# Widening the node-feature table into `xe` through SBUF during the histogram stage

A Trainium2 kernel in raw Bass, reviewed for correctness before it was run.

## The reference

~~~python
import numpy as np
import jax
import jax.numpy as jnp
def _softmax(x, axis=-1):
    return jax.nn.softmax(x, axis=axis)
def _gelu(x):
    return jax.nn.gelu(x, approximate=True)
def _silu(x):
    return jax.nn.silu(x)
def _sigmoid(x):
    return jax.nn.sigmoid(x)
def _layernorm(x, axis=-1, eps=1e-05):
    m = jnp.mean(x, axis=axis, keepdims=True)
    v = jnp.var(x, axis=axis, keepdims=True)
    return (x - m) / jnp.sqrt(v + eps)
def _scatter_add(tgt, idx, src, axis=0):
    return tgt.at[idx].add(src)
def _segment_sum(src, seg, n):
    return jax.ops.segment_sum(src, seg, n)
kernel_name = 'mk_gnn_resnorm_d4_gnn_r64_1dfcb5'
def setup_inputs(seed: int=0):
    np.random.seed(seed)
    _w = jnp.asarray
    def _rec_inputs():
        import jax
        import jax.numpy as jnp
        _gk = jax.random.key(seed)
        x = -0.000202 + 1 * jax.random.normal(jax.random.fold_in(_gk, 1), (100000, 64), jnp.float32)
        src = jax.random.randint(jax.random.fold_in(_gk, 2), (50000,), 0, 100000, jnp.int32)
        dst = jax.random.randint(jax.random.fold_in(_gk, 3), (50000,), 0, 100000, jnp.int32)
        _o = jnp.argsort(dst, stable=True)
        src = src[_o]
        dst = dst[_o]
        edge_type_200 = jax.random.randint(jax.random.fold_in(_gk, 12), (50000,), 0, 200, jnp.int32)
        edge_weight = jax.random.uniform(jax.random.fold_in(_gk, 13), (50000,), jnp.float32, 0.0, 1)
        return (x, src, dst, edge_type_200, edge_weight)
    x, src, dst, edge_type_200, edge_weight = _rec_inputs()
    def _L0_gnn_setup():
        import jax, jax.numpy as jnp
        import numpy as np
        N_ENTITIES = 100000
        N_EDGES = 500000
        N_RELATIONS = 200
        DIM = 64
        HEADS = 4
        POW_ITER = 5
        ALPHA = 0.1
        LEAKY_SLOPE = 0.01
        EPS = 1e-16
        def _segment_softmax(scores, seg_ids, num_segments):
            m = jax.ops.segment_max(scores, seg_ids, num_segments=num_segments)
            e = jnp.exp(scores - m[seg_ids])
            denom = jax.ops.segment_sum(e, seg_ids, num_segments=num_segments)
            return e / (denom[seg_ids] + EPS)
        key = jax.random.key(seed)
        ks = jax.random.split(key, 11)
        scale = 0.1
        return {'entity_embed': jax.random.normal(ks[0], (N_ENTITIES, DIM), jnp.float32), 'relation_embed': jax.random.normal(ks[1], (N_RELATIONS, DIM), jnp.float32), 'W_h': jax.random.normal(ks[2], (DIM, HEADS * DIM), jnp.float32) * scale, 'W_t': jax.random.normal(ks[3], (DIM, HEADS * DIM), jnp.float32) * scale, 'W_r': jax.random.normal(ks[4], (DIM, HEADS * DIM), jnp.float32) * scale, 'att_h': jax.random.normal(ks[5], (HEADS, DIM), jnp.float32) * scale, 'att_t': jax.random.normal(ks[6], (HEADS, DIM), jnp.float32) * scale, 'att_r': jax.random.normal(ks[7], (HEADS, DIM), jnp.float32) * scale, 'W_o': jax.random.normal(ks[8], (HEADS * DIM, DIM), jnp.float32) * scale, 'edge_index': jax.random.randint(ks[9], (2, N_EDGES), 0, N_ENTITIES, jnp.int64), 'edge_type': jax.random.randint(ks[10], (N_EDGES,), 0, N_RELATIONS, jnp.int64)}
    _L0_gnn_all = _L0_gnn_setup()
    _L0_gnn_in = {k: v for k, v in _L0_gnn_all.items() if k in ('relation_embed', 'W_h', 'W_t', 'W_r', 'att_h', 'att_t', 'att_r', 'W_o')}
    del _L0_gnn_all
    def _L1_gnn_setup():
        import jax, jax.numpy as jnp
        import numpy as np
        N = 100000
        E = 12500
        D = 64
        NUM_ROUNDS = 4
        EPS = 1e-05
        key = jax.random.key(seed)
        k0, k1, k2 = jax.random.split(key, 3)
        x = jax.random.normal(k0, (N, D), dtype=jnp.float32)
        edge_index = jax.random.randint(k1, (2, E), 0, N, dtype=jnp.int32)
        W = jax.random.normal(k2, (D, D), dtype=jnp.float32) * (1.0 / np.sqrt(D))
        b = jnp.zeros((D,), dtype=jnp.float32)
        gamma = jnp.ones((D,), dtype=jnp.float32)
        beta = jnp.zeros((D,), dtype=jnp.float32)
        return {'x': x, 'edge_index': edge_index, 'W': W, 'b': b, 'gamma': gamma, 'beta': beta, 'num_rounds': NUM_ROUNDS}
    _L1_gnn_all = _L1_gnn_setup()
    _L1_gnn_in = {k: v for k, v in _L1_gnn_all.items() if k in ('W', 'b', 'gamma', 'beta')}
    del _L1_gnn_all
    def _L2_gnn_setup():
        import jax, jax.numpy as jnp
        import numpy as np
        N_NODES = 100000
        N_EDGES_DIR = 12500
        F_IN = 64
        F_OUT = 64
        K = 3
        def _cheb_forward(x, edge_weight, W, bias, edge_index):
            row, col = (edge_index[0], edge_index[1])
            n = x.shape[0]
            deg = jax.ops.segment_sum(edge_weight, row, num_segments=n)
            safe_deg = jnp.where(deg > 0, deg, 1.0)
            dinv = jnp.where(deg > 0, jax.lax.rsqrt(safe_deg), 0.0)
            w = -dinv[row] * edge_weight * dinv[col]
            def prop(t):
                return jax.ops.segment_sum(w[:, None] * t[col], row, num_segments=n)
            Tx0 = x
            out = Tx0 @ W[0]
            Tx1 = prop(Tx0)
            out = out + Tx1 @ W[1]
            for k in range(2, W.shape[0]):
                Tx2 = 2.0 * prop(Tx1) - Tx0
                out = out + Tx2 @ W[k]
                Tx0, Tx1 = (Tx1, Tx2)
            return out + bias
        key = jax.random.key(seed)
        k1, k2, k3, k4, k5 = jax.random.split(key, 5)
        src = jax.random.randint(k1, (N_EDGES_DIR,), 0, N_NODES)
        dst = jax.random.randint(k2, (N_EDGES_DIR,), 0, N_NODES)
        dst = jnp.where(dst == src, (dst + 1) % N_NODES, dst)
        edge_index = jnp.stack([jnp.concatenate([src, dst]), jnp.concatenate([dst, src])])
        edge_weight = jnp.ones((2 * N_EDGES_DIR,), jnp.float32)
        x = jax.random.normal(k3, (N_NODES, F_IN), jnp.float32)
        W = jax.random.normal(k4, (K, F_IN, F_OUT), jnp.float32) * (1.0 / np.sqrt(F_IN * K))
        bias = jax.random.normal(k5, (F_OUT,), jnp.float32) * 0.01
        return {'x': x, 'edge_index': edge_index, 'edge_weight': edge_weight, 'W': W, 'bias': bias}
    _L2_gnn_all = _L2_gnn_setup()
    _L2_gnn_in = {k: v for k, v in _L2_gnn_all.items() if k in ('W', 'bias')}
    del _L2_gnn_all
    def _L3_gnn_setup():
        import jax, jax.numpy as jnp
        import numpy as np
        N = 100000
        E = 25000
        D = 64
        O = 64
        BN_EPS = 1e-05
        key = jax.random.key(seed)
        ks = jax.random.split(key, 8)
        x = jax.random.normal(ks[0], (N, D), dtype=jnp.float32)
        edge_index = jax.random.randint(ks[1], (2, E), 0, N, dtype=jnp.int64)
        s = 1.0 / np.sqrt(D)
        W_lin = jax.random.uniform(ks[2], (D, D), jnp.float32, -s, s)
        b_lin = jax.random.uniform(ks[3], (D,), jnp.float32, -s, s)
        eps = jnp.zeros((1,), jnp.float32)
        W1 = jax.random.uniform(ks[4], (D, D), jnp.float32, -s, s)
        gamma = jnp.ones((D,), jnp.float32)
        beta = jnp.zeros((D,), jnp.float32)
        W2 = jax.random.uniform(ks[5], (O, D), jnp.float32, -s, s)
        return {'x': x, 'edge_index': edge_index, 'W_lin': W_lin, 'b_lin': b_lin, 'eps': eps, 'W1': W1, 'gamma': gamma, 'beta': beta, 'W2': W2}
    _L3_gnn_all = _L3_gnn_setup()
    _L3_gnn_in = {k: v for k, v in _L3_gnn_all.items() if k in ('W_lin', 'b_lin', 'eps', 'W1', 'gamma', 'beta', 'W2')}
    del _L3_gnn_all
    return {'x': x, 'src': src, 'dst': dst, 'edge_type_200': edge_type_200, 'edge_weight': edge_weight, 'L0_gnn_relation_embed': _L0_gnn_in['relation_embed'], 'L0_gnn_W_h': _L0_gnn_in['W_h'], 'L0_gnn_W_t': _L0_gnn_in['W_t'], 'L0_gnn_W_r': _L0_gnn_in['W_r'], 'L0_gnn_att_h': _L0_gnn_in['att_h'], 'L0_gnn_att_t': _L0_gnn_in['att_t'], 'L0_gnn_att_r': _L0_gnn_in['att_r'], 'L0_gnn_W_o': _L0_gnn_in['W_o'], 'L1_gnn_W': _L1_gnn_in['W'], 'L1_gnn_b': _L1_gnn_in['b'], 'L1_gnn_gamma': _L1_gnn_in['gamma'], 'L1_gnn_beta': _L1_gnn_in['beta'], 'L2_gnn_W': _L2_gnn_in['W'], 'L2_gnn_bias': _L2_gnn_in['bias'], 'L3_gnn_W_lin': _L3_gnn_in['W_lin'], 'L3_gnn_b_lin': _L3_gnn_in['b_lin'], 'L3_gnn_eps': _L3_gnn_in['eps'], 'L3_gnn_W1': _L3_gnn_in['W1'], 'L3_gnn_gamma': _L3_gnn_in['gamma'], 'L3_gnn_beta': _L3_gnn_in['beta'], 'L3_gnn_W2': _L3_gnn_in['W2']}
def reference(x, src, dst, edge_type_200, edge_weight, L0_gnn_relation_embed, L0_gnn_W_h, L0_gnn_W_t, L0_gnn_W_r, L0_gnn_att_h, L0_gnn_att_t, L0_gnn_att_r, L0_gnn_W_o, L1_gnn_W, L1_gnn_b, L1_gnn_gamma, L1_gnn_beta, L2_gnn_W, L2_gnn_bias, L3_gnn_W_lin, L3_gnn_b_lin, L3_gnn_eps, L3_gnn_W1, L3_gnn_gamma, L3_gnn_beta, L3_gnn_W2):
    import jax
    import jax.numpy as jnp
    def _L0_gnn_ref(entity_embed, relation_embed, W_h, W_t, W_r, att_h, att_t, att_r, W_o, edge_index, edge_type):
        import jax, jax.numpy as jnp
        import numpy as np
        N_ENTITIES = 100000
        N_EDGES = 500000
        N_RELATIONS = 200
        DIM = 64
        HEADS = 4
        POW_ITER = 5
        ALPHA = 0.1
        LEAKY_SLOPE = 0.01
        EPS = 1e-16
        def _segment_softmax(scores, seg_ids, num_segments):
            m = jax.ops.segment_max(scores, seg_ids, num_segments=num_segments)
            e = jnp.exp(scores - m[seg_ids])
            denom = jax.ops.segment_sum(e, seg_ids, num_segments=num_segments)
            return e / (denom[seg_ids] + EPS)
        head_ids, tail_ids = (edge_index[0], edge_index[1])
        Wh = (entity_embed[head_ids] @ W_h).reshape(-1, HEADS, DIM)
        Wt = (entity_embed[tail_ids] @ W_t).reshape(-1, HEADS, DIM)
        Wr = (relation_embed[edge_type] @ W_r).reshape(-1, HEADS, DIM)
        s_h = jnp.sum(jnp.tanh(Wh) * att_h[None], axis=-1)
        s_t = jnp.sum(jnp.tanh(Wt) * att_t[None], axis=-1)
        s_r = jnp.sum(jnp.tanh(Wr) * att_r[None], axis=-1)
        scores = jax.nn.leaky_relu(s_h + s_t + s_r, negative_slope=LEAKY_SLOPE)
        att = _segment_softmax(scores, head_ids, N_ENTITIES)
        A = (1.0 - ALPHA) * att
        Z0 = entity_embed[:, None, :]
        Z_init = jnp.broadcast_to(Z0, (N_ENTITIES, HEADS, DIM))
        def step(Z, _):
            msgs = A[:, :, None] * Z[tail_ids]
            Z_new = jax.ops.segment_sum(msgs, head_ids, num_segments=N_ENTITIES) + ALPHA * Z0
            return (Z_new, None)
        Z, _ = jax.lax.scan(step, Z_init, None, length=POW_ITER)
        out = Z.reshape(N_ENTITIES, HEADS * DIM) @ W_o
        return out
    def _L1_gnn_ref(x, edge_index, W, b, gamma, beta, num_rounds):
        import jax, jax.numpy as jnp
        import numpy as np
        N = 100000
        E = 12500
        D = 64
        NUM_ROUNDS = 4
        EPS = 1e-05
        n = x.shape[0]
        loops = jnp.arange(n, dtype=edge_index.dtype)
        src = jnp.concatenate([edge_index[0], loops])
        dst = jnp.concatenate([edge_index[1], loops])
        deg = jax.ops.segment_sum(jnp.ones_like(dst, dtype=x.dtype), dst, num_segments=n)
        dis = jnp.where(deg > 0, jax.lax.rsqrt(deg), 0.0)
        norm = dis[src] * dis[dst]
        for _ in range(num_rounds):
            h = x @ W
            msgs = h[src] * norm[:, None]
            agg = jax.ops.segment_sum(msgs, dst, num_segments=n) + b
            mu = agg.mean(axis=-1, keepdims=True)
            var = agg.var(axis=-1, keepdims=True)
            x = (agg - mu) * jax.lax.rsqrt(var + EPS) * gamma + beta
        return x
    def _L2_gnn_ref(x, edge_index, edge_weight, W, bias):
        import jax, jax.numpy as jnp
        import numpy as np
        N_NODES = 100000
        N_EDGES_DIR = 12500
        F_IN = 64
        F_OUT = 64
        K = 3
        def _cheb_forward(x, edge_weight, W, bias, edge_index):
            row, col = (edge_index[0], edge_index[1])
            n = x.shape[0]
            deg = jax.ops.segment_sum(edge_weight, row, num_segments=n)
            safe_deg = jnp.where(deg > 0, deg, 1.0)
            dinv = jnp.where(deg > 0, jax.lax.rsqrt(safe_deg), 0.0)
            w = -dinv[row] * edge_weight * dinv[col]
            def prop(t):
                return jax.ops.segment_sum(w[:, None] * t[col], row, num_segments=n)
            Tx0 = x
            out = Tx0 @ W[0]
            Tx1 = prop(Tx0)
            out = out + Tx1 @ W[1]
            for k in range(2, W.shape[0]):
                Tx2 = 2.0 * prop(Tx1) - Tx0
                out = out + Tx2 @ W[k]
                Tx0, Tx1 = (Tx1, Tx2)
            return out + bias
        return _cheb_forward(x, edge_weight, W, bias, edge_index)
    def _L3_gnn_ref(x, edge_index, W_lin, b_lin, eps, W1, gamma, beta, W2):
        import jax, jax.numpy as jnp
        import numpy as np
        N = 100000
        E = 25000
        D = 64
        O = 64
        BN_EPS = 1e-05
        dst, src = (edge_index[0], edge_index[1])
        h = x @ W_lin.T + b_lin
        message = jax.nn.relu(h[src])
        aggregate = jax.ops.segment_sum(message, dst, num_segments=x.shape[0])
        z = x * (1.0 + eps) + aggregate
        z1 = z @ W1.T
        mean = jnp.mean(z1, axis=0)
        var = jnp.mean((z1 - mean) ** 2, axis=0)
        zn = (z1 - mean) * jax.lax.rsqrt(var + BN_EPS) * gamma + beta
        out = jax.nn.relu(zn) @ W2.T
        return out
    edge_index = jnp.stack([src, dst])
    x = _layernorm(x + _L0_gnn_ref(x, L0_gnn_relation_embed, L0_gnn_W_h, L0_gnn_W_t, L0_gnn_W_r, L0_gnn_att_h, L0_gnn_att_t, L0_gnn_att_r, L0_gnn_W_o, edge_index, edge_type_200), axis=-1)
    x = _layernorm(x + _L1_gnn_ref(x, edge_index, L1_gnn_W, L1_gnn_b, L1_gnn_gamma, L1_gnn_beta, 4), axis=-1)
    x = _layernorm(x + _L2_gnn_ref(x, edge_index, edge_weight, L2_gnn_W, L2_gnn_bias), axis=-1)
    x = _layernorm(x + _L3_gnn_ref(x, edge_index, L3_gnn_W_lin, L3_gnn_b_lin, L3_gnn_eps, L3_gnn_W1, L3_gnn_gamma, L3_gnn_beta, L3_gnn_W2), axis=-1)
    return x
_drawn_inputs = setup_inputs
def setup_inputs(seed=0):
    import zlib
    import numpy as np
    out = dict(_drawn_inputs(seed))
    spreads = {'L1_gnn_b': (0.0, 0.1),
     'L1_gnn_gamma': (1.0, 0.2),
     'L1_gnn_beta': (0.0, 0.1),
     'L3_gnn_gamma': (1.0, 0.2),
     'L3_gnn_beta': (0.0, 0.272)}
    factors = {'L0_gnn_relation_embed': 3.984,
     'L0_gnn_W_h': 6.226,
     'L0_gnn_W_t': 3.755,
     'L0_gnn_W_r': 3.719,
     'L0_gnn_att_h': 6.692,
     'L0_gnn_att_t': 3.852,
     'L0_gnn_att_r': 3.701,
     'L2_gnn_bias': 8.0,
     'L3_gnn_b_lin': 4.049}
    for name, (base, spread) in spreads.items():
        noise = np.random.default_rng([zlib.crc32(name.encode()), seed]).standard_normal(out[name].shape)
        drawn = base * np.exp(spread * noise) if base else spread * noise
        out[name] = jnp.asarray(drawn.astype(out[name].dtype))
    for name, factor in factors.items():
        out[name] = (out[name] * factor).astype(out[name].dtype)
    return out
~~~

## The kernel before

This version passed the check below.

Parts that the change does not touch are left out, as marked.

~~~python
from contextlib import ExitStack, contextmanager
import concourse.bass as bass
from concourse import mybir
P = 128
N = 100000
E = 50000
D = 64
H = 4
R = 200
BLK = 256
NBLK = 392
NP = BLK * NBLK
J = NP // P
TILES = 392
EP = TILES * P
CT = 7
CH = CT * P
PAIRS = TILES // (2 * CT)
Q = 98
BIG = float(1 << 20)
NONE = float(EP)
ALU = mybir.AluOpType
ACT = mybir.ActivationFunctionType
AX = mybir.AxisListType
# ... lines 25 to 61 left out
SPENT = []
@contextmanager
def semaphore(nc, name):
    handle = nc.alloc_semaphore(name=name)
# ... lines 66 to 73 left out
def tensors(nc, ctx):
    t = Tensors()
    def sb(name, shape, dt=F32):
        return ctx.enter_context(nc.sbuf_tensor(name, shape, dt))
    def dram(name, shape, dt=F32):
        return nc.dram_tensor(name, shape, dt).ap()
# ... lines 80 to 92 left out
    t.turned = sb("turned", [Q, 2, 4, BLK])
    t.xe = dram("xe", [NP, D + 1])
    t.in_degree = dram("in_degree", [NP, 1])
    return t
def constants(nc, t):
    with ExitStack() as ctx:
        diff = ctx.enter_context(nc.sbuf_tensor("diff", [P, BLK], I32))
        row = ctx.enter_context(nc.sbuf_tensor("row", [P, NBLK], I32))
        made = ctx.enter_context(semaphore(nc, "iotas_made"))
# ... lines 102 to 116 left out
            nc.vector.tensor_scalar(t.beforea[:, 1, :], diff[:], float(P), None, ALU.is_gt)
def digits(dve, link, key_i, lo, hi, tmp):
    link(dve.tensor_scalar(tmp, key_i, BLK - 1, None, ALU.bitwise_and))
    link(dve.tensor_copy(lo, tmp))
    link(dve.tensor_scalar(tmp, key_i, 8, None, ALU.logical_shift_right))
    link(dve.tensor_copy(hi, tmp))
def histogram(nc, t, x, lo, hi):
    with ExitStack() as ctx:
        def sb(name, shape, dt=F32):
            return ctx.enter_context(nc.sbuf_tensor(name, shape, dt))
        def sem(name):
            return ctx.enter_context(semaphore(nc, name))
        SLOTS = 4
        oh = sb("onehots", [P, SLOTS, 2, BLK + NBLK], F16)
        zeros = sb("hist_zeros", [P, NBLK], F16)
        blank = sb("blank", [P, H * D])
        cnt = sb("counts", [P, 2, 2, NBLK])
        rows = sb("row_sums", [P, 4])
        rowsb = sb("row_sums_b", [P, 4, P])
        incl = sb("inclusive", [P, NBLK])
        node = sb("node_rows", [P, 2, 2, NBLK])
        flag = sb("node_flags", [P, 2, NBLK])
        ps = ctx.enter_context(nc.psum_tensor("hist_ps", [P, 8, 512], F32))
        ready = sem("onehots_ready")
        used = sem("onehots_used")
        zero = sem("hist_zero")
        chain = sem("hist_chain")
        pe = sem("hist_pe")
        stored = sem("hist_stored")
        blank_made, cleared = sem("blank_made"), sem("tables_cleared")
        block = ctx.enter_context(nc.Block())
        @block.scalar
        def _(act):
            for m in range(8):
                rows = slice(m * NP // 8, (m + 1) * NP // 8)
                act.dma_start(t.xe[rows, 0:D], x[rows, :]).then_inc(cleared, 16)
            act.wait_ge(blank_made, 1)
            for tab in (t.edges_a, t.edges_b, t.cheb_rows):
                act.dma_start(tab[EP:EP + P, :], blank[:, 0:tab.shape[1]]).then_inc(cleared, 16)
            act.wait_ge(cleared, 16 * 11)
        @block.vector
        def _(dve):
            nc.vector.memset(zeros[:], 0.0).then_inc(zero, 1)
            nc.vector.memset(blank[:], 0.0).then_inc(blank_made, 1)
            @repeat(dve, TILES // SLOTS)
            def _(i):
                for u in range(SLOTS):
                    wait(dve, used, i * SLOTS + u + 3 - SLOTS)
                    for k in range(2):
                        nc.vector.tensor_scalar(oh[:, u, k, 0:BLK], t.iota[:, 0:BLK],
                                                lo[:, k, bass.ds(i * SLOTS + u, 1)], None, ALU.is_equal)
                        last = nc.vector.tensor_scalar(oh[:, u, k, BLK:], t.iota[:],
                                                       hi[:, k, bass.ds(i * SLOTS + u, 1)], None, ALU.is_equal)
                    last.then_inc(ready, 1)
            dve.wait_ge(used, TILES + 2)
            c = Chain(dve, chain)
            for k in range(2):
                c.link(nc.vector.tensor_copy(cnt[:, k, :, :], ps[:, 2 * k:2 * k + 2, 0:NBLK]))
                c.link(nc.vector.tensor_reduce(rows[:, 2 * k:2 * k + 2], cnt[:, k, :, :], AX.X, ALU.add))
                for m in range(2):
                    c.link(nc.vector.tensor_scalar(rowsb[:, 2 * k + m, :], t.ones[:],
                                                   rows[:, 2 * k + m:2 * k + m + 1], None, ALU.mult))
            for k in range(2):
                dve.wait_ge(pe, 2 * k + 1)
                c.link(nc.vector.tensor_copy(t.base_lo[:, k, :], ps[:, 4, 0:BLK]))
                c.link(nc.vector.tensor_tensor_scan(incl[:], t.ones[:, 0:1].to_broadcast([P, NBLK]), ps[:, 5, 0:NBLK],
                                                    0.0, ALU.mult, ALU.add))
                c.link(nc.vector.tensor_tensor(t.base_hi[:, k, :], incl[:], ps[:, 5, 0:NBLK], ALU.subtract))
                if k == 0:
                    dve.wait_ge(pe, 2)
                    for m in range(2):
                        c.link(nc.vector.tensor_tensor(node[:, 0, m, :], ps[:, 6 + m, 0:NBLK], t.base_hi[:, 0, :], ALU.add))
                        c.link(nc.vector.tensor_scalar(flag[:, m, :], cnt[:, 0, m, :], 0.0, None, ALU.is_gt))
                        c.link(nc.vector.tensor_tensor(node[:, 0, m, :], node[:, 0, m, :], cnt[:, 0, m, :], ALU.add))
# ... lines 191 to 205 left out
            @repeat(pe_, TILES // SLOTS)
            def _(i):
                for u in range(SLOTS):
                    pe_.wait_ge(ready, i * SLOTS + u + 1)
                    for k in range(2):
                        for m in range(2):
                            ins = nc.tensor.matmul(ps[:, 2 * k + m, 0:NBLK], oh[:, u, k, m * P:(m + 1) * P],
                                                   oh[:, u, k, BLK:], start=False, stop=False, skip_group_check=True)
                    ins.then_inc(used, 1)
            for k in range(2):
                pe_.wait_ge(chain, [8, 11][k])
                for m in range(2):
                    nc.tensor.matmul(ps[:, 4, 0:BLK], rowsb[:, 2 * k + m, :], t.beforea[:, m, :], start=m == 0, stop=m == 1)
                for m in range(2):
                    ins = nc.tensor.matmul(ps[:, 5, 0:NBLK], t.ones[:], cnt[:, k, m, :], start=m == 0, stop=m == 1)
                ins.then_inc(pe, 1)
                if k == 0:
                    nc.tensor.matmul(ps[:, 6, 0:NBLK], t.beforef[:], cnt[:, 0, 0, :], start=True, stop=True)
                    nc.tensor.matmul(ps[:, 7, 0:NBLK], t.ones[:], cnt[:, 0, 0, :], start=True, stop=False)
                    nc.tensor.matmul(ps[:, 7, 0:NBLK], t.beforef[:], cnt[:, 0, 1, :], start=False, stop=True).then_inc(pe, 1)
            for k in range(2):
                for g in range(4):
                    pe_.wait_ge(chain, 24 if k == 0 else 24 + g + 1)
                    for m in range(2):
                        src = node[:, 0, m, :] if k == 0 else cnt[:, 1, m, :]
                        ins = nc.tensor.transpose(ps[0:Q, 4 + g, m * P:(m + 1) * P],
                                                  src[:, g * Q:(g + 1) * Q], t.ident[:])
                    ins.then_inc(pe, 1)
        @block.sync
        def _(sp):
            sp.wait_ge(chain, 32)
            sp.dma_start(t.in_degree.rearrange("(g q a) o -> q g (a o)", g=4, q=Q), t.turned[:, 1, :, :]).then_inc(stored, 16)
            sp.wait_ge(stored, 16)
def radix_pass(nc, t, name, pay, dig, width, base, dst, ends=False):
    W = [4, 2]
    with ExitStack() as ctx:
        def sb(n, shape, dt=F32):
            return ctx.enter_context(nc.sbuf_tensor(f"{name}_{n}", shape, dt))
        def sem(n):
            return ctx.enter_context(semaphore(nc, f"{name}_{n}"))
        oh = sb("onehot", [P, 2, 2, width], F16)
        junk = sb("junk", [P, 2, 2, width])
        pos = sb("pos", [P, 2, 2, CT])
        pos_i = sb("pos_i", [P, 2, 2, CT], I32)
        stage = [sb(f"stage{k}", [P, 2, CT, W[k]]) for k in range(2)]
        acc = ctx.enter_context(nc.psum_tensor(f"{name}_acc", [P, 2, 512], F32))
        ready, counted, freed, picked = ([sem(f"{n}{k}") for k in range(2)] for n in
                                         ("onehot_ready", "counted", "onehot_free", "picked"))
        posok = sem("positions_ready")
        staged, passed = sem("staged"), sem("passed")
        sent = [sem("sent0"), sem("sent1")]
        copied = sem("copied")
        block = ctx.enter_context(nc.Block())
        B = 2 * CT
        @block.sync
        def _(sp):
            if ends:
                at = t.xe.rearrange("(g q a) w -> q g a w", g=4, q=Q)
                for g in range(4):
                    sp.dma_start(at[:, g, :, D:D + 1], t.turned[:, 0, g, :].unsqueeze(2), allow_slow_non_contiguous=True).then_inc(copied, 16)
                sp.wait_ge(copied, 64)
# ... lines 267 to 307 left out
        def _(act):
            @repeat(act, PAIRS)
            def _(i):
                for u in range(2):
                    wait(act, sent[u], i * 16 * 2 * CT)
                    for k in range(2):
                        ins = nc.scalar.copy(stage[k][:, u, :, :], pay[k][:, bass.ds(i * B + u * CT, CT), 0:W[k]])
                    ins.then_inc(staged, 1)
        @block.gpsimd
# ... lines 317 to 330 left out
def sort_edges(nc, t, x, src, dst, etype, weight):
    with ExitStack() as ctx:
        def sb(name, shape, dt=F32):
            return ctx.enter_context(nc.sbuf_tensor(name, shape, dt))
# ... lines 335 to 341 left out
        with ExitStack() as c2:
            loaded = c2.enter_context(semaphore(nc, "edges_loaded"))
            chain = c2.enter_context(semaphore(nc, "digit_chain"))
# ... lines 345 to 363 left out
        with ExitStack() as c2:
            loaded = c2.enter_context(semaphore(nc, "by_lo_loaded"))
            chain = c2.enter_context(semaphore(nc, "digit2_chain"))
# ... lines 367 to 380 left out
def add_tensors(nc, ctx, t):
    def sb(name, shape, dt=F32):
        return ctx.enter_context(nc.sbuf_tensor(name, shape, dt))
    def dram(name, shape, dt=F32):
        return nc.dram_tensor(name, shape, dt).ap()
# ... lines 386 to 410 left out
    t.edges_b = dram("edges_b", [EP + P, H * D])
    t.sum0 = dram("sum0", [NP + 512, D + 1])
    t.sum_s = dram("sum_s", [NP + 512, D])
    t.sum_t = dram("sum_t", [NP + 512, D])
    t.cheb_msg = dram("cheb_msg", [TILES // CT, P, CT * D])
    t.cheb_rows = dram("cheb_rows", [EP + P, D])
def segment_scan(nc, t, name, factor, adds, outs, reverse, biggest=False):
    C = len(adds)
# ... lines 419 to 423 left out
    with ExitStack() as ctx:
        ends = ctx.enter_context(nc.sbuf_tensor(f"{name}_ends", [P, 2, C], F32))
        across = ctx.enter_context(nc.sbuf_tensor(f"{name}_across", [C, 4, P], F32))
        into = ctx.enter_context(nc.sbuf_tensor(f"{name}_into", [P, C], F32))
        whole = ctx.enter_context(nc.sbuf_tensor(f"{name}_whole", [P, 1], F32))
        ps = ctx.enter_context(nc.psum_tensor(f"{name}_ps", [P, 3, 512], F32))
        chain = ctx.enter_context(semaphore(nc, f"{name}_chain"))
        turned = ctx.enter_context(semaphore(nc, f"{name}_turned"))
# ... lines 432 to 461 left out
def to_tiles(nc, t, name, rows, outs):
    F = len(rows)
    with ExitStack() as ctx:
        flat = ctx.enter_context(nc.sbuf_tensor(f"{name}_flat", [Q, F, 4, P], F32))
        ps = ctx.enter_context(nc.psum_tensor(f"{name}_ps", [P, 2, 512], F32))
        loaded = ctx.enter_context(semaphore(nc, f"{name}_loaded"))
        turned = ctx.enter_context(semaphore(nc, f"{name}_turned"))
        read = ctx.enter_context(semaphore(nc, f"{name}_read"))
        block = ctx.enter_context(nc.Block())
        @block.sync
        def _(sp):
            for f in range(F):
                sp.dma_start(flat[:, f], rows[f].rearrange("(c q p) -> q c p", c=4, q=Q)).then_inc(loaded, 16)
        @block.tensor
        def _(pe):
# ... lines 477 to 488 left out
def edge_fields(nc, t):
    with ExitStack() as ctx:
        def sb(name, shape, dt=F32):
            return ctx.enter_context(nc.sbuf_tensor(name, shape, dt))
# ... lines 493 to 507 left out
        with ExitStack() as c2:
            ps = c2.enter_context(nc.psum_tensor("field_ps", [P, 3, 512], F32))
            loaded = c2.enter_context(semaphore(nc, "rows_loaded"))
            ends = c2.enter_context(semaphore(nc, "key_ends_set"))
            chain = c2.enter_context(semaphore(nc, "field_chain"))
            stored = c2.enter_context(semaphore(nc, "fields_stored"))
            types_ok = c2.enter_context(semaphore(nc, "types_ok"))
            firsts_ok = c2.enter_context(semaphore(nc, "firsts_ok"))
            turned = c2.enter_context(semaphore(nc, "firsts_turned"))
            types_turned = c2.enter_context(semaphore(nc, "types_turned"))
            types_kept = c2.enter_context(semaphore(nc, "types_kept"))
            made = c2.enter_context(semaphore(nc, "row_made"))
# ... lines 520 to 524 left out
            def _(sp):
# ... lines 526 to 528 left out
                for k in range(2):
                    rows = sums[k].rearrange("(p j) w -> p j w", p=P)
                    sp.dma_start(keys[1:P, k, 0:1], rows[0:P - 1, TILES - 1, 0:1], allow_slow_non_contiguous=True).then_inc(loaded, 16)
                    sp.dma_start(keys[0:P - 1, k, TILES + 1:TILES + 2], rows[1:P, 0, 0:1], allow_slow_non_contiguous=True).then_inc(loaded, 16)
                sp.wait_ge(types_kept, 1)
                sp.dma_start(t.rel_row[0].rearrange("(c q p) -> q c p", c=4, q=Q), types_rows[:]).then_inc(stored, 16)
# ... lines 535 to 546 left out
            def _(dve):
# ... lines 548 to 578 left out
                for k, (span, node) in enumerate(((t.span_s, t.fix_node_s), (t.span_t, t.fix_node_t))):
# ... lines 580 to 594 left out
                    c.link(nc.vector.tensor_tensor(a, a, b, ALU.max))
                    c.link(nc.vector.scalar_tensor_tensor(d, row[:], float(NP), first, ALU.add, ALU.subtract))
                    c.link(nc.vector.tensor_tensor(d, d, a, ALU.mult))
                    c.link(nc.vector.tensor_tensor(d, d, first, ALU.add))
# ... lines 599 to 602 left out
    with ExitStack() as ctx:
        tmp = ctx.enter_context(nc.sbuf_tensor("dinv_tmp", [P, 2, TILES], F32))
        chain = ctx.enter_context(semaphore(nc, "dinv_chain"))
        root = ctx.enter_context(semaphore(nc, "dinv_root"))
# ... lines 607 to 631 left out
def weights(nc, ctx, t, w):
    def sb(name, shape, dt=F32):
        return ctx.enter_context(nc.sbuf_tensor(name, shape, dt))
# ... lines 635 to 647 left out
    t.center2 = sb("center2", [P, P])
    t.rows = sb("rows", [1, 4, 2 * D])
    t.gamma1 = sb("gamma1", [P, D])
    t.beta1 = sb("beta1", [P, D])
    t.gb3 = sb("gb3", [P, 2])
    t.eps1 = sb("eps1", [P, 1])
    with ExitStack() as c2:
        def tmp(name, shape):
            return c2.enter_context(nc.sbuf_tensor(name, shape, F32))
        def sem(name):
            return c2.enter_context(semaphore(nc, name))
# ... lines 659 to 666 left out
        ps = c2.enter_context(nc.psum_tensor("w_ps", [P, 4, 512], F32))
        cleared, loaded, chain, pe_done, act_done = sem("w_cleared"), sem("w_loaded"), sem("w_chain"), sem("w_pe"), sem("w_act")
        block = c2.enter_context(nc.Block())
        loads = [(t.w_ht[0:D, :], w["L0_gnn_W_h"]), (t.w_ht[D:P, :], w["L0_gnn_W_t"]), (t.w_r[:], w["L0_gnn_W_r"]),
# ... lines 671 to 676 left out
        for h in (0, 1):
            half = slice(h * D, (h + 1) * D)
            loads.append((wo4[half], w["L0_gnn_W_o"].rearrange("(h k) d -> k h d", h=H)))
            for n, a in enumerate((w["L1_gnn_W"], w["L2_gnn_W"][0], w["L2_gnn_W"][2], w["L3_gnn_W1_T"], w["L3_gnn_W2_T"])):
# ... lines 681 to 690 left out
        def _(sp):
            sp.wait_ge(cleared, 1)
            for dst, src in loads:
                sp.dma_start(dst, src, allow_slow_non_contiguous=True).then_inc(loaded, 16)
        @block.vector
        def _(dve):
            for a in (t.dense0, t.dense1, t.dense2, t.dense3, t.out3, t.center2, t.rows):
                nc.vector.memset(a[:], 0.0)
            nc.vector.memset(t.att[:], 0.0).then_inc(cleared, 1)
            dve.wait_ge(cleared, 1)
            dve.wait_ge(loaded, 16 * len(loads))
            c = Chain(dve, chain)
# ... lines 703 to 711 left out
            def centred(dst, src, parts=P):
# ... lines 713 to 715 left out
                for a, b, p in dst:
                    c.link(nc.vector.tensor_scalar(a, b, mean[p, n:n + 1], None, ALU.subtract))
            up, down = slice(0, D), slice(D, P)
            def diagonal(big, s):
                return [(big[up, 0:D], stack[up, s, :], up), (big[down, D:P], stack[down, s, :], down)]
# ... lines 721 to 727 left out
            for m in range(2):
                centred([(t.wo_c[:, m, :], wo[:, m, :], slice(0, P))], wo[:, m, :])
            centred([(t.cheb_c[:], t.cheb_c[:], slice(0, P))], t.cheb_c[:])
            for n in range(2):
                for h in (0, 1):
                    centred([(t.rows[0:1, n, h * D:(h + 1) * D], brow[0:1, n, h * D:(h + 1) * D], slice(0, 1))],
                            brow[0:1, n, h * D:(h + 1) * D], 1)
            c.link(nc.vector.tensor_copy(t.rows[0:1, 2, :], brow[0:1, 2, :]))
            dve.wait_ge(pe_done, 1)
            nc.vector.tensor_copy(relt[:], ps[0:D, 0, 0:R]).then_inc(pe_done, 1)
# ... lines 738 to 762 left out
def edge_scores(nc, t, x):
    with ExitStack() as ctx:
        def sb(name, shape, dt=F32):
            return ctx.enter_context(nc.sbuf_tensor("sc_" + name, shape, dt))
        def sem(name):
            return ctx.enter_context(semaphore(nc, "sc_" + name))
# ... lines 769 to 781 left out
        psx = ctx.enter_context(nc.psum_tensor("sc_psx", [P, 2, 512], F32))
        psz = ctx.enter_context(nc.psum_tensor("sc_psz", [P, 2, 2, 512], F32))
        pss = ctx.enter_context(nc.psum_tensor("sc_pss", [P, 2, 512], F32))
# ... lines 785 to 788 left out
        ids, sp_passed = sem("ids"), sem("sp_passed")
        followed, blank_made, cleared = sem("followed"), sem("blank_made"), sem("cleared")
        block = ctx.enter_context(nc.Block())
        parts = ((0, 512), (512, CH))
        @block.gpsimd
        def _(pool):
            nc.gpsimd.iota(relid_i[:], [[R // 2, 2]], base=0, channel_multiplier=1).then_inc(ids, 1)
            @repeat(pool, PAIRS)
            def _(i):
                for u in range(2):
# ... lines 799 to 803 left out
                    for c in range(CT):
                        for g, (rows, cols) in enumerate(((x, slice(0, D)), (t.xe, slice(D, 2 * D + 1)))):
                            pool.indirect_dma_start(out=got[:, u, c, cols], out_offset=None, in_=rows,
                                                    in_offset=bass.IndirectOffsetOnAxis(idx[:, u, g, c:c + 1], 0)
                                                    ).then_inc(gathered[u], 16)
# ... lines 809 to 830 left out
        def _(act):
            act.wait_ge(blank_made, 1)
            clears = 0
            for tab in (t.sum0, t.sum_s, t.sum_t):
                flat = tab.rearrange("(p r) w -> p (r w)", p=P)
                for a in range(0, flat.shape[1], blank.shape[1]):
                    b = min(flat.shape[1], a + blank.shape[1])
                    act.dma_start(flat[:, a:b], blank[:, 0:b - a]).then_inc(cleared, 16)
                    clears += 1
            def indices(u, at):
                nc.scalar.copy(idx[:, u, 0, :], t.s_col[:, at])
                nc.scalar.copy(idx[:, u, 1, :], t.t_col[:, at]).then_inc(idx_ready[u], 1)
            for u in range(2):
                indices(u, slice(u * CT, (u + 1) * CT))
            @skewed(act, PAIRS, 1)
            def _(ago):
# ... lines 847 to 849 left out
                for i, u in ago(1):
# ... lines 851 to 859 left out
                    for b, (lo, hi) in enumerate(parts):
                        ins = nc.scalar.copy(raw[:, u, lo:hi], pss[0:H, b, 0:hi - lo])
                    ins.then_inc(raw_ready[u], 1)
            act.wait_ge(cleared, 16 * clears)
        @block.vector
        def _(dve):
# ... lines 866 to 889 left out
        def _(pe):
            @skewed(pe, PAIRS, 1)
            def _(ago):
# ... lines 893 to 899 left out
                for i, u in ago(1):
                    pe.wait_ge(xt_ready[u], i + 1)
                    def project(q):
                        g, m, z = q // 2, q % 2, q % 2
                        half = slice(g * D, (g + 1) * D)
                        wait(pe, tanh_ready[z], (i * 2 + u) * 2 + q // 2)
                        for b, (lo, hi) in enumerate(parts):
# ... lines 907 to 932 left out
def edge_softmax(nc, t):
    with ExitStack() as ctx:
        def sb(name, shape, dt=F32):
            return ctx.enter_context(nc.sbuf_tensor("sm_" + name, shape, dt))
# ... lines 937 to 958 left out
        with ExitStack() as c2:
            ready = c2.enter_context(semaphore(nc, "sm_ready"))
# ... lines 961 to 974 left out
        with ExitStack() as c2:
            chain = c2.enter_context(semaphore(nc, "sm_chain"))
# ... lines 977 to 983 left out
def edge_pass(nc, t, name, kind, runs, span, fix, table=None, idx=None, put=None, target=None):
    heads = kind in ("heads", "heads_out")
    W = H * D if heads else D
    G = table.shape[1] if table is not None else 0
    O = target.shape[1]
    turned = kind in ("heads_out", "cheb2")
    C = {"heads_out": 2, "cheb2": 1}.get(kind, 0)
    M = C * P if turned else W
# ... lines 992 to 994 left out
    apart = turned or kind == "cheb1"
    banks = kind == "heads" and table is not None
    with ExitStack() as ctx:
        def sb(n, shape, dt=F32):
            return ctx.enter_context(nc.sbuf_tensor(f"{name}_{n}", shape, dt))
        def sem(n):
            return ctx.enter_context(semaphore(nc, f"{name}_{n}"))
        def sems(n):
            return [sem(n + str(u)) for u in range(2)]
        def psum(n, shape):
            return ctx.enter_context(nc.psum_tensor(f"{name}_{n}", shape, F32))
# ... lines 1006 to 1011 left out
        runs_now = sb("runs_now", [P, 2, CT])
        if table is not None:
            gidx = sb("gather_idx", [P, 2, CT], I32)
            got = sb("got", [P, 2, CT, G])
# ... lines 1016 to 1048 left out
        def _(pool):
            def gather(i, u):
# ... lines 1051 to 1060 left out
                for c in range(CT):
                    pool.indirect_dma_start(out=got[:, u, c, :], out_offset=None, in_=table,
                                            in_offset=bass.IndirectOffsetOnAxis(gidx[:, u, c:c + 1], 0)
                                            ).then_inc(gathered[u], 16)
            def scatter(i, u):
# ... lines 1066 to 1068 left out
                for c in range(CT):
                    pool.indirect_dma_start(out=target, out_offset=bass.IndirectOffsetOnAxis(pidx[:, u, c:c + 1], 0),
                                            in_=out[:, u, c, :], in_offset=None, bounds_check=NP - 1,
                                            oob_is_err=False).then_inc(stored[u], 16)
            if table is not None:
                lag = (2 if turned else 1) if nodes else 0
                @skewed(pool, PAIRS, lag)
# ... lines 1076 to 1105 left out
        def _(dve):
# ... lines 1107 to 1113 left out
            def _(ago):
                for i, u in ago(0):
                    at = bass.ds((i * 2 + u) * CT, CT)
                    if table is not None:
                        dve.wait_ge(gathered[u], (i + 1) * 16 * CT)
                    if side is not None and not banks:
                        dve.wait_ge(side_in[u], (i + 1) * 16)
                    if heads:
                        def four(a):
                            return a.unsqueeze(2).to_broadcast([P, CT, H, D])
                        att = t.att_e[:, :, at].rearrange("p h c -> p c h").unsqueeze(3).to_broadcast([P, CT, H, D])
                        if table is None:
                            m = msg[:, u].rearrange("p c (h d) -> p c h d", h=H)
                            nc.vector.tensor_tensor(m, four(sides[:, u]), att, ALU.mult).then_inc(msg_ready[u], 1)
# ... lines 1128 to 1196 left out
            WI = D if kind == "heads_out" else O
# ... lines 1198 to 1202 left out
        def _(act):
            if kind == "gin":
                act.dma_start(lin[D:D + 1, :], t.b_lin).then_inc(setup, 16)
            if table is not None:
                for u in range(2):
                    nc.scalar.copy(gidx[:, u], idx[:, u * CT:(u + 1) * CT]).then_inc(idx_ready[u], 1)
            @repeat(act, PAIRS)
            def _(i):
                for u in range(2):
                    at = bass.ds((i * 2 + u) * CT, CT)
                    wait(act, *msg_used(i, u))
                    nc.scalar.copy(runs_now[:, u], runs[:, at]).then_inc(runs_ready[u], 1)
                    if banks:
                        act.wait_ge(side_in[u], (i + 1) * 16)
                        wait(act, added, i * 2 + u - 1)
                        nc.scalar.activation(ps_side[:, u, 0:CT * D], sides[:, u].rearrange("p c d -> p (c d)"), ACT.Identity,
                                             scale=0.1).then_inc(side_scaled[u], 1)
                    if table is not None:
                        act.wait_ge(gathered[u], (i + 1) * 16 * CT)
                        nc.scalar.copy(gidx[:, u], idx[:, bass.ds((i * 2 + 2 + u) * CT, CT)]).then_inc(idx_ready[u], 1)
                    if nodes:
                        wait(act, stored[u], i * 16 * CT)
                        nc.scalar.copy(pidx[:, u], put[:, at]).then_inc(put_ready[u], 1)
                    if kind == "cheb1":
                        act.wait_ge(msg_ready[u], i + 1)
# ... lines 1228 to 1234 left out
                    if turned:
                        act.wait_ge(rt_done, i * 2 + u + 1)
                        wait(act, product[1 - u], i + u)
                        for m in range(C):
                            for b, (lo, hi) in enumerate(parts):
                                ins = nc.scalar.copy(rt[:, m, lo:hi], ps_rt[:, m, b, 0:hi - lo])
                        ins.then_inc(rt_read, 1)
            for u in range(2):
# ... lines 1243 to 1245 left out
        def _(pe):
# ... lines 1247 to 1282 left out
            WI = D if kind == "heads_out" else O
            nc.tensor.matmul(ps_into[:, 0:WI], span[:], out[:, 1, CT - 1, 0:WI], start=True, stop=True).then_inc(into_summed, 1)
def attention(nc, t):
# ... lines 1286 to 1288 left out
    for k in range(1, 4):
        recycle(nc)
        a, b = tables[(k - 1) % 2], tables[k % 2]
        edge_pass(nc, t, f"hop{k}", "heads", t.runs_s, t.span_s, t.fix_edge, table=a, idx=t.next_col, target=b)
    recycle(nc)
    edge_pass(nc, t, "hop4", "heads_out", t.runs_s, t.span_s, t.fix_node_s, table=tables[1], idx=t.next_col, put=t.put_s, target=t.sum0)
T = 14
TD = T * D
STEPS = J // (2 * T)
EPS = 1e-5
def chunk(table, i, u, width=D):
    return table[0:NP, :].rearrange("(p j) w -> p j w", p=P)[:, bass.ds((i * 2 + u) * T, T), 0:width]
def per_node(col):
    return col.unsqueeze(2).to_broadcast([P, T, D])
def per_feature(row):
    return row.unsqueeze(1).to_broadcast([P, T, D])
def dense_pass(nc, t, name, kind, src, add, weight, outs, bias=None, x1=None):
    gathered_in = kind in ("round", "join")
    with ExitStack() as ctx:
        def sb(n, shape, dt=F32):
            return ctx.enter_context(nc.sbuf_tensor(f"{name}_{n}", shape, dt))
        def sems(n):
            return [ctx.enter_context(semaphore(nc, f"{name}_{n}{u}")) for u in range(2)]
        A = add.shape[1]
# ... lines 1313 to 1321 left out
        if bias is not None:
# ... lines 1323 to 1325 left out
            bias_chain = ctx.enter_context(semaphore(nc, f"{name}_bias_chain"))
        banks = 1 if kind == "join" else 2
        ps_t = ctx.enter_context(nc.psum_tensor(f"{name}_ps_t", [P, banks, 1024], F32))
        ps_v = ctx.enter_context(nc.psum_tensor(f"{name}_ps_v", [P, banks, 1024], F32))
# ... lines 1330 to 1335 left out
        if kind == "join":
# ... lines 1337 to 1342 left out
            ps_g = ctx.enter_context(nc.psum_tensor(f"{name}_ps_g", [P, 2, 1024], F32))
            in2_ok, r_ready, g_product = sems("in2_ok"), sems("r_ready"), sems("g_product")
            folded = ctx.enter_context(semaphore(nc, f"{name}_folded"))
            rsq_ready, r_summed, r_var, r_root, r_inv = (sems("rsq_ready"), sems("r_summed"), sems("r_var"), sems("r_root"),
                                                         sems("r_inv"))
        bias_turned, bias_ok = (ctx.enter_context(semaphore(nc, f"{name}_{n}")) for n in ("bias_turned", "bias_ok"))
        sp_passed = ctx.enter_context(semaphore(nc, f"{name}_sp_passed"))
        block = ctx.enter_context(nc.Block())
        TURN, PROD, NORM, SHIFT, JOIN = (2, 3, 4, 5, 6) if gathered_in else (1, 2, 3, 4, None)
# ... lines 1352 to 1413 left out
        def _(dve):
            if bias is not None:
                c = Chain(dve, bias_chain)
                if kind == "join":
                    f = Chain(dve, folded)
                    f.link(nc.vector.memset(gw[:], 0.0))
                    halves = [(slice(h * D, (h + 1) * D), slice(h * D, (h + 1) * D)) for h in range(2)]
                    blocks = [(gw[p, q], weight[p, q], t.gamma1[p], gmean[p, 0:1]) for p, q in halves]
                    blocks += [(grow[:, q], t.rows[0:1, bias, q], t.gamma1[0:1], gmean[0:1, 2 + n:3 + n])
                               for n, (_, q) in enumerate(halves)]
                    for made, given, gamma, mean in blocks:
# ... lines 1425 to 1515 left out
        def _(pe):
            if bias is not None:
                ins = nc.tensor.matmul(ps_t[0:3, 0, 0:P], t.ones[0:1, 0:3], t.rows[0:1, bias, :], start=True, stop=True)
                if kind == "join":
                    pe.wait_ge(folded, 20)
# ... lines 1521 to 1558 left out
        def _(act):
            @skewed(act, STEPS, JOIN if kind == "join" else NORM)
            def _(ago):
# ... lines 1562 to 1568 left out
                for i, u in ago(TURN):
                    act.wait_ge(turned[u], i + 1)
                    wait(act, (g_product if kind == "join" else product)[u], i)
                    nc.scalar.copy(gt[:, u], ps_t[:, u % banks, 0:TD]).then_inc(gt_ready[u], 1)
                for i, u in ago(PROD):
                    if gathered_in:
# ... lines 1575 to 1586 left out
def node_degrees(nc, t, ctx, part):
    with ExitStack() as c2:
        n = f"deg{part}_"
        tmp = c2.enter_context(nc.sbuf_tensor(n + "tmp", [P, 2, J], F32))
        loaded = c2.enter_context(semaphore(nc, n + "loaded"))
        chain = c2.enter_context(semaphore(nc, n + "chain"))
        root = c2.enter_context(semaphore(nc, n + "root"))
        block = c2.enter_context(nc.Block())
        if part == 0:
            index = c2.enter_context(nc.sbuf_tensor(n + "index", [P, J], I32))
# ... lines 1597 to 1623 left out
def gin_first(nc, t, x3, add, z1t):
    with ExitStack() as ctx:
        def sb(n, shape, dt=F32):
            return ctx.enter_context(nc.sbuf_tensor(f"bn_{n}", shape, dt))
        def sem(n):
            return ctx.enter_context(semaphore(nc, f"bn_{n}"))
# ... lines 1630 to 1635 left out
        ps_t = ctx.enter_context(nc.psum_tensor("bn_ps_t", [P, 2, 1024], F32))
        ps_z = ctx.enter_context(nc.psum_tensor("bn_ps_z", [P, 2, 1024], F32))
# ... lines 1638 to 1650 left out
        def _(dve):
# ... lines 1652 to 1660 left out
            for h in range(2):
                half = slice(h * D, (h + 1) * D)
                for k in range(2):
                    nc.vector.tensor_copy(fold[half, k * D:(k + 1) * D], t.ident[half, half])
# ... lines 1665 to 1694 left out
        def _(act):
            @repeat(act, STEPS)
            def _(i):
                for u in range(2):
                    act.wait_ge(turned[u], i + 1)
                    wait(act, product[u], i)
                    nc.scalar.copy(gt[:, u], ps_t[:, u, 0:TD]).then_inc(gt_ready[u], 1)
                for u in range(2):
                    c = bass.ds(i * 2 + u, 1)
# ... lines 1704 to 1714 left out
def gin_last(nc, t, x3, z1t, out):
    with ExitStack() as ctx:
        def sb(n, shape, dt=F32):
            return ctx.enter_context(nc.sbuf_tensor(f"last_{n}", shape, dt))
        def sem(n):
            return ctx.enter_context(semaphore(nc, f"last_{n}"))
# ... lines 1721 to 1724 left out
        ps_v = ctx.enter_context(nc.psum_tensor("last_ps_v", [P, 2, 1024], F32))
# ... lines 1726 to 1792 left out
def node_tensors(nc, ctx, t):
    def sb(name, shape, dt=F32):
        return ctx.enter_context(nc.sbuf_tensor(name, shape, dt))
    def dram(name, shape, dt=F32):
        return nc.dram_tensor(name, shape, dt).ap()
# ... lines 1798 to 1801 left out
    t.bn = sb("bn", [P, 2])
    t.x1 = dram("x1", [NP, D])
    t.xt = dram("xt", [NP, D])
    t.x2 = dram("x2", [NP, D])
    t.xs = dram("xs", [NP, D])
    t.x3 = dram("x3", [NP, D])
    t.z1t = dram("z1t", [2 * STEPS, P, TD])
def four_layers(nc, w, out):
    SPENT.clear()
    with ExitStack() as ctx:
# ... lines 1812 to 1825 left out
        for k in range(4):
            recycle(nc)
            edge_pass(nc, t, f"gcn{k}", "plain", t.runs_t, t.span_t, t.fix_node_t, table=t.xt, idx=t.t_row_s, put=t.put_t, target=t.sum_t)
            if k < 3:
                dense_pass(nc, t, f"round{k}", "round", t.xt, t.sum_t, t.dense1, [t.xt], bias=0)
            else:
                dense_pass(nc, t, "join", "join", t.xt, t.sum_t, t.dense1, [t.x2, t.xs], bias=0, x1=t.x1)
        recycle(nc)
        edge_pass(nc, t, "cheb1", "cheb1", t.runs_s, t.span_s, t.fix_edge, table=t.xs, idx=t.t_col, target=t.cheb_rows)
        recycle(nc)
        edge_pass(nc, t, "cheb2", "cheb2", t.runs_s, t.span_s, t.fix_node_s, table=t.cheb_rows, idx=t.next_col, put=t.put_s, target=t.sum_s)
# ... lines 1837 to 1843 left out
def kernel(**inputs):
# ... lines 1845 to 1864 left out
    for name, v in arrays.items():
        w[name] = nc.dram_tensor(f"in_{name}", v.shape, mybir.dt.from_np(v.dtype), kind="ExternalInput").ap()
    out = nc.dram_tensor("out", [NP, D], F32, kind="ExternalOutput").ap()
# ... lines 1868 to 1871 left out
~~~

## The change

The node features `x` (64 columns) must be copied into the 65-column table `xe`. The former DRAM-to-DRAM copies wrote 64-column rows at a 65-column pitch. The new code loads `x` in 16 chunks into a double-buffered `narrow` tile and widens each chunk on ScalarE into a double-buffered `wide` tile whose last column is zero. Each widened chunk is then stored to `xe` as one contiguous run per partition, while VectorE and TensorE build the histogram.

~~~diff
--- before.py
+++ after.py
@@ -143,21 +143,32 @@
         chain = sem("hist_chain")
         pe = sem("hist_pe")
         stored = sem("hist_stored")
         blank_made, cleared = sem("blank_made"), sem("tables_cleared")
+        XC = 16
+        narrow, wide = sb("x_narrow", [P, 2, J // XC, D]), sb("x_wide", [P, 2, J // XC, D + 1])
+        x_in, x_wide, x_out = sem("x_in"), sem("x_wide"), sem("x_out")
+        def part(table, m):
+            return table.rearrange("(p j) w -> p j w", p=P)[:, m * (J // XC):(m + 1) * (J // XC), :]
         block = ctx.enter_context(nc.Block())
         @block.scalar
         def _(act):
-            for m in range(8):
-                rows = slice(m * NP // 8, (m + 1) * NP // 8)
-                act.dma_start(t.xe[rows, 0:D], x[rows, :]).then_inc(cleared, 16)
             act.wait_ge(blank_made, 1)
             for tab in (t.edges_a, t.edges_b, t.cheb_rows):
                 act.dma_start(tab[EP:EP + P, :], blank[:, 0:tab.shape[1]]).then_inc(cleared, 16)
-            act.wait_ge(cleared, 16 * 11)
+            for m in range(XC):
+                act.wait_ge(x_in, 16 * (m + 1))
+                if m >= 2:
+                    act.wait_ge(x_out, 16 * (m - 1))
+                nc.scalar.copy(wide[:, m % 2, :, 0:D], narrow[:, m % 2]).then_inc(x_wide, 1)
+                act.wait_ge(x_wide, m + 1)
+                act.dma_start(part(t.xe, m), wide[:, m % 2]).then_inc(x_out, 16)
+            act.wait_ge(x_out, 16 * XC)
+            act.wait_ge(cleared, 48)
         @block.vector
         def _(dve):
             nc.vector.memset(zeros[:], 0.0).then_inc(zero, 1)
+            nc.vector.memset(wide[:, :, :, D:], 0.0)
             nc.vector.memset(blank[:], 0.0).then_inc(blank_made, 1)
             @repeat(dve, TILES // SLOTS)
             def _(i):
                 for u in range(SLOTS):
@@ -232,8 +243,12 @@
                                                   src[:, g * Q:(g + 1) * Q], t.ident[:])
                     ins.then_inc(pe, 1)
         @block.sync
         def _(sp):
+            for m in range(XC):
+                if m >= 2:
+                    sp.wait_ge(x_wide, m - 1)
+                sp.dma_start(narrow[:, m % 2], part(x, m)).then_inc(x_in, 16)
             sp.wait_ge(chain, 32)
             sp.dma_start(t.in_degree.rearrange("(g q a) o -> q g (a o)", g=4, q=Q), t.turned[:, 1, :, :]).then_inc(stored, 16)
             sp.wait_ge(stored, 16)
 def radix_pass(nc, t, name, pay, dig, width, base, dst, ends=False):
~~~

## The check

The check is the build for the chip, then a run in the instruction-level simulator with its race detector on. The run must end, and the outputs must be finite and agree with the reference within bounds. The ways it can end:

A. it passes
B. a data race: two accesses to the same memory (SBUF, PSUM or DRAM) that nothing orders, a PSUM bank conflict among them
C. a semaphore race: a wait that different increments can meet, or an increment or clear that is not ordered with a wait and can change what the wait sees
D. deadlock or hang: instructions wait on each other for ever, whether the build finds the cycle, the simulator stops, or the run times out
E. NaN or inf turns up in an output or on the way
F. wrong values: finite, but they differ from the reference by more than the check allows
G. a read of memory that was never written or still holds another tile's data, or an access out of bounds
H. the build refuses the kernel: no space, an operand or instruction that the hardware rules do not allow, or a check of the builder such as low-precision accumulation
I. the chip stops the program with an error

## The review, before the run

**Shapes and space.** `J` is 784 and `XC` is 16, so each chunk is 49 rows per partition. `part(x, m)` and `narrow[:, m % 2]` are both [128, 49, 64]. `part(t.xe, m)` and `wide[:, m % 2]` are both [128, 49, 65]. The old `x[rows, :]` ran up to `NP`, so `x` has the padded row count and "(p j) w" divides. The new tiles take 25,088 and 25,480 bytes per partition beside roughly 31 KB of other histogram tiles. That is likely to fit, although the persistent tensors are only partly visible.

**Uninitialised reads.** Columns 0:D of `wide` come from the copy. Column D comes from `nc.vector.memset(wide[:, :, :, D:], 0.0)`, which carries no increment. It precedes the `blank` memset that raises `blank_made` on the same engine, and ScalarE waits on that before anything else. `weights` already uses this idiom: several memsets, with an increment only on the last. Safe.

**Column D of `xe`.** It is zeroed here. The radix pass with `ends` overwrites it later, after this block has waited `act.wait_ge(x_out, 16 * XC)` for every store. Safe.

**`x_wide`.** Only in-order ScalarE copies raise it, by 1. Before reloading a half, SP waits `sp.wait_ge(x_wide, m - 1)`, which means copies 0..m-2 are finished. The copy that last read this half is m-2. Exact. ScalarE also waits `m + 1` before issuing the store, so the store sees the finished copy.

**`cleared`.** Three DMAs and one wait for 48, the full total. Safe.

**Progress.** SP issues loads 0 and 1 without waiting, and load m needs copy m-2. Copy m needs load m and store m-2. There is no cycle. SP reaches `sp.wait_ge(chain, 32)` after 16 loads, and the histogram chain does not depend on them.

**`x_in`, the least trusted place.** All 16 loads increment one semaphore, and two are in flight together. At m = 0 SP has issued loads 0 and 1, so up to 32 increments are on their way. ScalarE waits `act.wait_ge(x_in, 16 * (m + 1))`, that is 16.

A DMA's 16 is made of separate increments from engines that finish independently. The Trainium skill's DMA page says two in-flight DMAs sharing a semaphore can satisfy the earlier threshold before the earlier one has landed. It asks for one semaphore per in-flight slot. Ten increments from load 0 plus six from load 1 meet 16 while part of `narrow[:, 0]` is still stale.

The overlap persists. When ScalarE waits for 16(m+1), load m+1 may already be issued, since it only needs copy m-1. The wait is ambiguous for m = 0..14. Sharing the SP queue does not help, because completion is not FIFO per issuing engine.

**`x_out` has the same defect.** At m = 2 stores 0 and 1 are issued, and `act.wait_ge(x_out, 16 * (m - 1))` asks for 16. Increments from store 1 can stand in for missing ones from store 0, whose half of `wide` is about to be overwritten. This holds for m = 2..15. Only the final wait for 256 is unambiguous.

The rest of the kernel avoids the pattern. `sent`, `gathered[u]`, `stored[u]` and `side_in[u]` are one per slot, and shared semaphores such as `cleared` and `copied` are awaited at their full total. The new code departs from that. A race detector should object at the `x_in` wait or, failing that, report the unordered access to `narrow` or `wide`.

**Numerics.** Plain fp32 copies, so no change.

A 14%, B 9%, C 71%, D 1%, E 0%, F 1%, G 1%, H 3%, I 0%.

Forecast: C

## The result

The version failed with a semaphore race.

~~~text
SemaphoreRace: Activation (I-131) waits for semaphore $111 x_in >= 16, which can be met by SP (I-505) (incremented it to 16) and also by SP (I-506) (incremented it to 32): on hardware the wait may pass after either.
~~~

## The repair

A later version passed the same check. Against the failing version:

~~~diff
--- before.py
+++ after.py
@@ -140,35 +140,37 @@
         ready = sem("onehots_ready")
         used = sem("onehots_used")
         zero = sem("hist_zero")
         chain = sem("hist_chain")
         pe = sem("hist_pe")
         stored = sem("hist_stored")
         blank_made, cleared = sem("blank_made"), sem("tables_cleared")
         XC = 16
         narrow, wide = sb("x_narrow", [P, 2, J // XC, D]), sb("x_wide", [P, 2, J // XC, D + 1])
-        x_in, x_wide, x_out = sem("x_in"), sem("x_wide"), sem("x_out")
+        x_in, x_out = ([sem(f"{n}{u}") for u in range(2)] for n in ("x_in", "x_out"))
+        x_wide = sem("x_wide")
         def part(table, m):
             return table.rearrange("(p j) w -> p j w", p=P)[:, m * (J // XC):(m + 1) * (J // XC), :]
         block = ctx.enter_context(nc.Block())
         @block.scalar
         def _(act):
             act.wait_ge(blank_made, 1)
             for tab in (t.edges_a, t.edges_b, t.cheb_rows):
                 act.dma_start(tab[EP:EP + P, :], blank[:, 0:tab.shape[1]]).then_inc(cleared, 16)
             for m in range(XC):
-                act.wait_ge(x_in, 16 * (m + 1))
+                act.wait_ge(x_in[m % 2], 16 * (m // 2 + 1))
                 if m >= 2:
-                    act.wait_ge(x_out, 16 * (m - 1))
+                    act.wait_ge(x_out[m % 2], 16 * (m // 2))
                 nc.scalar.copy(wide[:, m % 2, :, 0:D], narrow[:, m % 2]).then_inc(x_wide, 1)
                 act.wait_ge(x_wide, m + 1)
-                act.dma_start(part(t.xe, m), wide[:, m % 2]).then_inc(x_out, 16)
-            act.wait_ge(x_out, 16 * XC)
+                act.dma_start(part(t.xe, m), wide[:, m % 2]).then_inc(x_out[m % 2], 16)
+            for u in range(2):
+                act.wait_ge(x_out[u], 16 * XC // 2)
             act.wait_ge(cleared, 48)
         @block.vector
         def _(dve):
             nc.vector.memset(zeros[:], 0.0).then_inc(zero, 1)
             nc.vector.memset(wide[:, :, :, D:], 0.0)
             nc.vector.memset(blank[:], 0.0).then_inc(blank_made, 1)
             @repeat(dve, TILES // SLOTS)
             def _(i):
                 for u in range(SLOTS):
@@ -241,19 +243,19 @@
                         src = node[:, 0, m, :] if k == 0 else cnt[:, 1, m, :]
                         ins = nc.tensor.transpose(ps[0:Q, 4 + g, m * P:(m + 1) * P],
                                                   src[:, g * Q:(g + 1) * Q], t.ident[:])
                     ins.then_inc(pe, 1)
         @block.sync
         def _(sp):
             for m in range(XC):
                 if m >= 2:
                     sp.wait_ge(x_wide, m - 1)
-                sp.dma_start(narrow[:, m % 2], part(x, m)).then_inc(x_in, 16)
+                sp.dma_start(narrow[:, m % 2], part(x, m)).then_inc(x_in[m % 2], 16)
             sp.wait_ge(chain, 32)
             sp.dma_start(t.in_degree.rearrange("(g q a) o -> q g (a o)", g=4, q=Q), t.turned[:, 1, :, :]).then_inc(stored, 16)
             sp.wait_ge(stored, 16)
 def radix_pass(nc, t, name, pay, dig, width, base, dst, ends=False):
     W = [4, 2]
     with ExitStack() as ctx:
         def sb(n, shape, dt=F32):
             return ctx.enter_context(nc.sbuf_tensor(f"{name}_{n}", shape, dt))
         def sem(n):
~~~

## Why

**The fault.** All 16 loads of `x` increment one semaphore: `sp.dma_start(narrow[:, m % 2], part(x, m)).then_inc(x_in, 16)`. ScalarE waits on it chunk by chunk with `act.wait_ge(x_in, 16 * (m + 1))`. The buffer has two slots, so two loads can be in flight while the wait can see only their combined count.

**How the message comes about.** On SP, the guard `if m >= 2:` lets loads 0 and 1 go out with no wait between them. On ScalarE, trip m = 0 waits for 16 * (0 + 1) = 16, which is the `x_in >= 16` of the message. The first increment on `x_in` brings it to 16 (load 0, I-505) and the second to 32 (load 1, I-506). Nothing makes load 0 finish before load 1 starts adding, so the checker reports that the wait "may pass after either".

The DMA page of the Trainium skill gives the hardware reason. The 16 is the sum of increments from SDMA engines that finish independently. Increments from load 1 can therefore complete the count while part of load 0 has not landed.

**Extent.** The first trip is not special. Load m + 1 needs only `x_wide` >= m, which is copy m - 1 finished. ScalarE finishes that copy before it waits for load m. The wait is ambiguous for m = 0 to 14. At m = 15 it asks for 256, the full total.

By the same count, `x_out` is at fault. At m = 2 stores 0 and 1 have been issued, and `act.wait_ge(x_out, 16 * (m - 1))` asks for 16 of a possible 32. This repeats to m = 15. The message names only `x_in`; the `x_out` finding comes from counting.

**The repair.** It makes one semaphore per slot:

- `.then_inc(x_in[m % 2], 16)` with `act.wait_ge(x_in[m % 2], 16 * (m // 2 + 1))`. Load m is issued only after `sp.wait_ge(x_wide, m - 1)`, so copy m - 2 is done. That copy itself waited for load m - 2, the previous load of the slot. At most one load per semaphore is in flight, and the threshold needs all 16 of its increments.
- `.then_inc(x_out[m % 2], 16)` with `act.wait_ge(x_out[m % 2], 16 * (m // 2))`. Before copy m, the slot has had m // 2 stores, and the wait asks for all of them. Store m is issued after that copy, so stores of one slot never overlap.

This cures the fault and does not merely quiet the checker, because each count now identifies one transfer. Loads of different slots still overlap, so the double buffering is kept.

The closing waits on `16 * XC // 2` = 128 per slot, 8 stores each, only follow from the split. The old final wait for 256 was already unambiguous. Moving `x_wide = sem("x_wide")` to its own line changes nothing.

**Not settled.** No run splits only `x_in`, so it is not shown that `x_out` would have been reported next. It is also not shown whether the failing version would have computed wrong values in the simulator.

## On a chip

Yes, it can do harm. The Trainium skill's DMA page reports stale partitions on trn2 when two in-flight DMAs shared a semaphore, gone once each in-flight buffer had its own. Here ScalarE could copy rows of `narrow` that have not landed, or overwrite a half of `wide` that a store is still reading, and so put wrong features into `xe` with no error; this kernel itself was not run on a chip.

## The review in hindsight

The forecast was right, and the place it trusted least is the one the tool names. The deciding step was counting issued loads against the threshold: "At m = 0 SP has issued loads 0 and 1, so up to 32 increments are on their way. ScalarE waits `act.wait_ge(x_in, 16 * (m + 1))`, that is 16." The message shows the same 16 and 32.

Two further steps held up. The review did not accept the shared SP queue as an ordering, and it carried the count over all trips and applied the same count to `x_out`. The repair changes both semaphores. The comparison with the kernel's per-slot `sent` and `gathered[u]` pointed to the form the repair takes.

## What to carry to other kernels

When a change adds a double-buffered DMA stream, count at each wait how many DMAs on that semaphore may already have been issued. If the total possible exceeds the threshold and nothing makes the earlier transfers finish before the later ones start adding, the wait does not say which transfer has landed. Give each in-flight slot its own semaphore, and check that the next DMA on it is issued only after the previous one has been waited for. Several DMAs may share a semaphore when the wait asks for their full total, as `cleared` does here.
